# A change to a kernel

A Trainium2 kernel in raw Bass. Each change is traced through the code before it is run; then its result is given, and at the end why.

## The inputs

From the reference program:

~~~python
kernel_name = 'mk_adaln_d1_jaxref_r8_f9248b'
_drawn_inputs = setup_inputs
def setup_inputs(seed: int=0):
    np.random.seed(seed)
    _w = jnp.asarray
    def _L0_attn_setup():
        import jax, jax.numpy as jnp
        import numpy as np
        D_MODEL, D_QKV, N_HEADS = (128, 64, 16)
        key = jax.random.key(seed)
        k_x, k_qkv, k_out = jax.random.split(key, 3)
        X = jax.random.normal(k_x, (2, 256, D_MODEL), dtype=jnp.float32)
        W_qkv = jax.random.normal(k_qkv, (D_MODEL, 3 * D_QKV * N_HEADS), dtype=jnp.float32) * D_MODEL ** (-0.5)
        W_out = jax.random.normal(k_out, (D_QKV * N_HEADS, D_MODEL), dtype=jnp.float32) * (D_QKV * N_HEADS) ** (-0.5)
        return {'X': X, 'W_qkv': W_qkv, 'W_out': W_out}
    _L0_attn_in = _L0_attn_setup()
    def _L0_ffn_setup():
        import jax, jax.numpy as jnp
        import numpy as np
        E = 8
        TOP_K = 2
        DIM = 128
        HID = 256
        key = jax.random.key(seed)
        k1, k2, k3, k4, k5 = jax.random.split(key, 5)
        s = 0.02
        x = jax.random.normal(k1, (2, 256, DIM), dtype=jnp.float32)
        Wg = jax.random.normal(k2, (DIM, E), dtype=jnp.float32) * s
        W1 = jax.random.normal(k3, (E, DIM, HID), dtype=jnp.float32) * s
        W2 = jax.random.normal(k4, (E, DIM, HID), dtype=jnp.float32) * s
        W3 = jax.random.normal(k5, (E, HID, DIM), dtype=jnp.float32) * s
        return {'x': x, 'Wg': Wg, 'W1': W1, 'W2': W2, 'W3': W3}
    _L0_ffn_in = _L0_ffn_setup()
    _L0_c = _w((lambda *s: np.random.randn(*s).astype(np.float32) * 0.05)(1, 128))
    _L0_wmod = _w((lambda *s: np.random.randn(*s).astype(np.float32) * 0.05)(128, 6 * 128) * 128 ** (-0.5))
    _d = {'L0_attn_X': _L0_attn_in['X'], 'L0_attn_W_qkv': _L0_attn_in['W_qkv'], 'L0_attn_W_out': _L0_attn_in['W_out'], 'L0_ffn_Wg': _L0_ffn_in['Wg'], 'L0_ffn_W1': _L0_ffn_in['W1'], 'L0_ffn_W2': _L0_ffn_in['W2'], 'L0_ffn_W3': _L0_ffn_in['W3'], 'L0_c': _L0_c, 'L0_wmod': _L0_wmod}
    _x0 = _d['L0_attn_X']
    _d['L0_attn_X'] = jax.random.normal(jax.random.fold_in(jax.random.key(seed), 1), (1, 2048, 128), dtype=_x0.dtype)
    del _x0
    return _d
def setup_inputs(seed=0):
    import zlib
    import numpy as np
    out = dict(_drawn_inputs(seed))
    spreads = {}
    factors = {'L0_ffn_Wg': 8.0, 'L0_ffn_W1': 8.0, 'L0_ffn_W2': 8.0, 'L0_ffn_W3': 8.0}
    for name, (base, spread) in spreads.items():
        noise = np.random.default_rng([zlib.crc32(name.encode()), seed]).standard_normal(out[name].shape)
        drawn = base * np.exp(spread * noise) if base else spread * noise
        out[name] = jnp.asarray(drawn.astype(out[name].dtype))
    for name, factor in factors.items():
        out[name] = (out[name] * factor).astype(out[name].dtype)
    return out
~~~

## The kernel

This version passes the check below. Parts that the changes do not touch are left out, as marked.

~~~python
from contextlib import ExitStack
import concourse.bass as bass
from concourse import mybir
F32 = mybir.dt.float32
F32R = mybir.dt.float32r
ALU = mybir.AluOpType
ACT = mybir.ActivationFunctionType
AX_X = mybir.AxisListType.X
P = 128
BANK = 512
HEADS = 16
DH = 64
EPS = 1e-5
NEVER = -3.0e38
TOP = 0.25
DVE_KTS = (11, 15)
POOL_ADDS = {kt: max(n, 1) for n, kt in enumerate(kt for kt in range(16) if kt not in DVE_KTS)}
POOL_PER_HALF = max(POOL_ADDS.values())
PT_RING = 4
RING = 3
NCHUNK = 4
KT = 16
STEPS = 2 * KT
DEN_AT = 3
OUT_AT = 11
PROJ_AT = (0, 2, 5, 7)
LAST_OUT_AT = 8
BACK_AT, NORM_AT, TURNED_AT, LOGITS_AT = 25, 28, 29, 30
SPLIT_AT = 12
TURN_AT = 30
MAX_FILLS = 4 * KT
MAX_BLOCKS = (0,) * 9 + (3, 4, 2, 3, 4, 4, 4) + (2, 2, 4, 3, 3, 3, 3, 3, 3, 3, 3, 3, 3, 2, 0, 0)
# ... lines 33 to 48 left out
def layer(nc, X, W_qkv, W_out, Wg, W1, W2, W3, C, Wmod, out):
    tokens, D = X.shape[1], X.shape[2]
    E, _, HID = W1.shape
    TT = tokens // P
    HH = HID // P
    PAIRS = HEADS // 2
    assert D == P and tokens == NCHUNK * BANK and HEADS * DH == W_out.shape[0] and HH == 2 and TT == KT
    FILLS_MOD, FILLS_LN = 1, TT // 4
    FILLS_PREP = NCHUNK + MAX_FILLS + 1
    def head_work(i, par, t):
        begins = isinstance(i, int) and i == 0
        ends = isinstance(i, int) and i == PAIRS - 1
        half = 2 * par + t // KT
        work = aux_work(t, not (ends and par == 1), not (begins and half == 0), half in (0, 3) and not (ends and half == 3))
        if ends and par == 1:
            work += {KT + LAST_OUT_AT: [("output", 0), ("output", 1)], BACK_AT: [("back", 0), ("back", 1)],
                     TURNED_AT: [("turned", 0), ("turned", 1)], LOGITS_AT: [("logits", 0)]}.get(t, [])
        return work
    FILLS_FIRST = sum(len(head_work(0, par, t)) for par in range(2) for t in range(STEPS))
    FILLS_TURN = sum(len(head_work(1, par, t)) for par in range(2) for t in range(STEPS))
    PROLOGUE = FILLS_MOD + FILLS_LN + FILLS_PREP
    def turn_fills(i):
        if isinstance(i, int) and i == 0:
            return PROLOGUE
        return PROLOGUE + FILLS_FIRST - FILLS_TURN + FILLS_TURN * i
    LAST = turn_fills(PAIRS - 1) + sum(len(head_work(PAIRS - 1, par, t)) for par in range(2) for t in range(STEPS))
    HALF_TILES = TT // 2
    ctx = ExitStack()
    with ctx:
        def sb(name, shape, dt=F32):
            return ctx.enter_context(nc.sbuf_tensor(name, shape, dt))
        def sem(name):
            return ctx.enter_context(nc.semaphore(name))
        x = sb("x", [P, TT, D])
        hT = sb("hT", [P, tokens])
        khl = [sb(f"khl{n}", [P, tokens], F32R) for n in range(2)]
        kh1 = [sb(f"kh1{n}", [DH + 1, tokens], F32R) for n in range(2)]
        qhh = [sb(f"qhh{n}", [P, tokens], F32R) for n in range(2)]
        qlm = [sb(f"qlm{n}", [DH + 1, tokens], F32R) for n in range(2)]
        v_h = [sb(f"v_h{n}", [P, KT, DH]) for n in range(2)]
        probs = sb("probs", [P, PT_RING, 2 * BANK])
        w_qkv = probs[:, 0:3, :].rearrange("p a b -> p (a b)")
        sum_pool = sb("sum_pool", [P, 2 * BANK])
        sum_dve = sb("sum_dve", [P, 2 * BANK])
        attn = sb("attn", [P, NCHUNK, BANK])
        y = sb("y", [P, tokens])
        rden = sb("rden", [P, BANK])
        w_head = [sb(f"w_head{n}", [P, 2 * DH]) for n in range(2)]
        wo_pair = sb("wo_pair", [P, 2, D])
        wmod = sb("wmod", [P, 6 * D])
        den = wmod[:, 0:BANK]
        ident = sb("ident", [P, P])
# ... lines 101 to 103 left out
        mods = sb("mods", [P, 8])
        modt = sb("modt", [P, 8])
        gb_row = sb("gb_row", [P, D])
        gb_tmp = sb("gb_tmp", [P, 2 * D])
        rank = sb("rank", [P, TT, E])
        stats = sb("stats", [P, TT, 6])
        mv = sb("mv", [P, TT, 2])
        rstd, var, std = sb("rstd", [P, TT]), sb("var", [P, TT]), sb("std", [P, TT])
        xn = sb("xn", [P, 4, D])
        max4 = sb("max4", [P, KT, NCHUNK])
        maxq = sb("maxq", [P, KT])
        neg_max = sb("neg_max", [KT, P], F32R)
        score = ctx.enter_context(nc.psum_tensor("score", [P, RING, BANK], F32))
        out_acc = ctx.enter_context(nc.psum_tensor("out_acc", [P, 2, BANK], F32))
        aux = ctx.enter_context(nc.psum_tensor("aux", [P, RING, BANK], F32))
        with nc.sbuf_tensor("v_all", [P, HEADS, KT * DH], F32) as v_all:
            pass
        with nc.sbuf_tensor("w1_w2", [P, 2, E, HID], F32) as w1_w2:
            pass
        h_high, h_low = sb("h_high", [P, tokens], F32R), sb("h_low", [P, tokens], F32R)
        w_lows = [sb(f"w_low{n}", [P, E * HID], F32R) for n in range(2)]
        w_highs = [khl[0], qhh[0]]
# ... lines 126 to 134 left out
        def ring_fill(k, moved):
            return aux[:, k % RING, :], k + moved - RING + 1 if k >= RING else moved, k + moved + 1
        def late_fill(k):
            return (aux, score)[k % 2][:, 2, :], LAST + max(k - 1, 0), LAST + k + 1
        modulation_in, x_in, w_qkv_in = sem("modulation_in"), sem("x_in"), sem("w_qkv_in")
        w_head_in = [sem("w_head_in0"), sem("w_head_in1")]
        v_in, wo_in, row_in, ffn_in = sem("v_in"), sem("wo_in"), sem("row_in"), sem("ffn_in")
        consts = sem("consts")
# ... lines 143 to 146 left out
        tile_ok = sem("tile_ok")
        fill = sem("fill")
        freed = sem("freed")
        v_fill = sem("v_fill")
        v_ok = sem("v_ok")
        high_ok = sem("high_ok")
        max_ok = sem("max_ok")
        scored = sem("scored")
        expd = sem("expd")
# ... lines 156 to 170 left out
        h_high_ok = sem("h_high_ok")
        h_low_ok = sem("h_low_ok")
# ... lines 173 to 178 left out
        def pair_loop(eng, body):
            body(0)
            with eng.Fori(1, PAIRS - 1) as i:
                body(i)
            body(PAIRS - 1)
        def chunk_loop(eng, body):
            body(0)
            body(1)
            with eng.Fori(2, NCHUNK) as j:
                body(j)
        def is_number(j, block_number, n):
            return isinstance(j, int) and block_number == n
        def is_first(i):
            return isinstance(i, int) and i == 0
        def is_last(i):
            return isinstance(i, int) and i == PAIRS - 1
        @block.sync
        def _(sp):
# ... lines 197 to 202 left out
            def max_row(n):
                sp.dma_start(qlm[n][DH:DH + 1, :].bitcast(F32), neg_max[:, :].bitcast(F32)
                             ).then_inc(row_in, 16)
# ... lines 206 to 209 left out
            def body(i):
                k, moved = 0, turn_fills(i)
                for par in range(2):
# ... lines 213 to 223 left out
                    for t in range(STEPS):
                        k += len(head_work(i, par, t))
                        if par == 0 and t == OUT_AT:
                            sp.wait_ge(freed, k + moved)
                            for s in range(2):
                                for n in range(2):
# ... lines 230 to 232 left out
                    if not (is_last(i) and par == 1):
                        sp.wait_ge(freed, k + moved)
                        max_row(nxt)
            pair_loop(sp, body)
            sp.wait_ge(v_in, 16 * HEADS)
            sp.dma_start(wg_sb, Wg).then_inc(ffn_in, 16)
            sp.dma_start(w1_w2[:, 0, :, :], W1.rearrange("e c n -> c e n")).then_inc(ffn_in, 16)
            sp.dma_start(w1_w2[:, 1, :, :], W2.rearrange("e c n -> c e n")).then_inc(ffn_in, 16)
            sp.dma_start(w3_sb, W3.rearrange("e (h p) c -> p (e h) c", p=P)).then_inc(ffn_in, 16)
            out_chunks = out[0].rearrange("(j t p) c -> j p t c", p=P, t=4)
            def store(j):
                sp.wait_ge(moe_ok, E * j + E)
                sp.dma_start(out_chunks[bass.ds(j, 1), :, :, :].rearrange("j p t c -> (j p) t c"), moe
                             ).then_inc(stored, 16)
            chunk_loop(sp, store)
            sp.wait_ge(stored, 16 * NCHUNK)
        @block.gpsimd
        def _(pool):
            pool.memset(ones[:, :], 1.0).then_inc(consts, 1)
            pool.memset(ident[:, :], 0.0).then_inc(consts, 1)
            for e in range(E):
                pool.memset(rank[:, :, e], float(E - e)).then_inc(consts, 1)
# ... lines 255 to 274 left out
        def _(act):
            act.wait_ge(modulation_in, 32)
            act.activation(silu_c[:, 1:2], silu_c[:, 0:1], ACT.Exp, scale=-1.0).then_inc(exp_c, 1)
            act.wait_ge(var_ok, 1)
            act.sqrt(std[:, :], var[:, :]).then_inc(std_ok, 1)
            def high_parts(n, c, k, moved):
                cols = slice(c * BANK, (c + 1) * BANK)
                act.wait_ge(fill, k + moved + 1)
                act.copy(qhh[n][0:DH, cols], aux[0:DH, k % RING, :])
                act.copy(qhh[n][DH:P, cols], aux[0:DH, k % RING, :])
                act.copy(kh1[n][0:DH, cols], aux[DH:P, k % RING, :])
                act.copy(khl[n][0:DH, cols], aux[DH:P, k % RING, :]).then_inc(high_ok, 1)
            for c in range(NCHUNK):
                high_parts(0, c, FILLS_MOD + FILLS_LN + c, 0)
            for n in range(2 * TT):
                t, g = divmod(n, 2)
                act.wait_ge(v_fill, n + 1)
                act.copy(v_all[:, 8 * g:8 * g + 8, DH * t:DH * (t + 1)],
                         score[:, n % RING, :].rearrange("p (h d) -> p h d", d=DH)).then_inc(v_ok, 1)
            def slot_free(i, half, kt):
                if is_first(i) and half == 0 and kt < PT_RING:
                    return
                act.wait_ge(pv_ok, 64 * i + 16 * half + kt - PT_RING + 1)
                old, before = (kt - PT_RING, 4 * i + half) if kt >= PT_RING else (kt - PT_RING + KT, 4 * i + half - 1)
                if old in POOL_ADDS:
                    act.wait_ge(pool_sum, POOL_PER_HALF * before + POOL_ADDS[old])
                else:
                    act.wait_ge(dve_sum, len(DVE_KTS) * before + DVE_KTS.index(old) + 1)
            def body(i):
                k, moved = 0, turn_fills(i)
                for par in range(2):
                    for t in range(STEPS):
                        for c in range(2):
                            act.wait_ge(scored, 128 * i + 64 * par + 2 * t + c + 1)
                            if c == 0:
                                slot_free(i, 2 * par + t // KT, t % KT)
# ... lines 311 to 314 left out
                            if what == "project":
                                high_parts(1 - par, n, k, moved)
                            k += 1
                        if is_last(i) and par == 1:
                            if 0 <= t - SPLIT_AT < 2 * NCHUNK:
                                weights_high(t - SPLIT_AT)
                            if t == NORM_AT - 1:
# ... lines 322 to 327 left out
            def weights_high(n):
                cols = slice(BANK * (n % 4), BANK * (n % 4 + 1))
                act.wait_ge(ffn_in, 64)
                whole = w1_w2[:, n // 4, :, :].rearrange("p e n -> p (e n)")
                act.copy(w_highs[n // 4][:, cols], whole[:, cols]).then_inc(w_high_ok, 1)
            def tokens_high(c, done):
                cols = slice(BANK * c, BANK * (c + 1))
                act.wait_ge(freed, done)
                act.copy(h_high[:, cols], hT[:, cols]).then_inc(h_high_ok, 1)
            def root(f):
                tiles = slice(HALF_TILES * f, HALF_TILES * (f + 1))
                act.wait_ge(var_ok, 2 + f)
                act.sqrt(std[:, tiles], var[:, tiles]).then_inc(std_ok, 1)
            def exp_logits(f):
                tiles = slice(HALF_TILES * f, HALF_TILES * (f + 1))
                act.wait_ge(logits_ok, 1 + f)
                act.activation(wt2[:, tiles], dlt[:, tiles], ACT.Exp).then_inc(exp_ok, 1)
# ... lines 345 to 361 left out
        def _(dve):
            did = [0]
            def link(ins):
                did[0] += 1
                ins.then_inc(dve_did, 1)
                dve.wait_ge(dve_did, did[0])
            def normalise(t, to):
                dve.tensor_scalar(to, x[:, t, :], mv[:, t, 0:1], rstd[:, t:t + 1],
                                  ALU.subtract, ALU.mult).then_inc(tile_ok, 1)
            def variances(t0, t1):
                for t in range(t0, t1 - 1):
                    dve.bn_stats(stats[:, t, :], x[:, t, :])
                link(dve.bn_stats(stats[:, t1 - 1, :], x[:, t1 - 1, :]))
                for t in range(t0, t1 - 1):
                    dve.bn_aggr(mv[:, t, :], stats[:, t, :])
                link(dve.bn_aggr(mv[:, t1 - 1, :], stats[:, t1 - 1, :]))
                dve.tensor_scalar_add(var[:, t0:t1], mv[:, t0:t1, 1], EPS).then_inc(var_ok, 1)
            def inverse_roots(t0, t1, n):
                r, s, v = (a[:, t0:t1] for a in (rstd, std, var))
                dve.wait_ge(std_ok, n)
                link(dve.reciprocal(r, s))
                link(dve.tensor_tensor(s, r, r, ALU.mult))
                link(dve.tensor_tensor(s, s, v, ALU.mult))
                link(dve.tensor_scalar(s, s, -0.5, 1.5, ALU.mult, ALU.add))
                link(dve.tensor_tensor(r, r, s, ALU.mult))
            def modulate(c, place, shift, scale):
                bank, _, filled = place
                dve.wait_ge(fill, filled)
                dve.tensor_scalar(hT[:, c * BANK:(c + 1) * BANK], bank, mods[:, scale:scale + 1],
                                  mods[:, shift:shift + 1], ALU.mult, ALU.add).then_inc(freed, 1)
            def floor_gate(gate, tmp, size):
                link(dve.scalar_tensor_tensor(out=size, in0=gate, scalar=-1.0, in1=gate, op0=ALU.mult, op1=ALU.max))
                link(dve.tensor_scalar(tmp, gate, 0.0, 2.0, ALU.is_ge, ALU.mult))
                link(dve.tensor_scalar(size, size, TOP, None, ALU.max))
                link(dve.scalar_tensor_tensor(out=gate, in0=tmp, scalar=-1.0, in1=size, op0=ALU.add, op1=ALU.mult))
# ... lines 397 to 401 left out
            link(dve.tensor_tensor(silu_c[:, 1:2], silu_c[:, 0:1], silu_c[:, 3:4], ALU.mult))
            dve.wait_ge(consts, 1)
            dve.tensor_scalar(c_wide[:, :], ones[:, :], silu_c[:, 1:2], None, ALU.mult).then_inc(silu_c_ok, 1)
            dve.wait_ge(x_in, 16)
            variances(0, TT)
            inverse_roots(0, TT, 1)
            for t in range(4):
                normalise(t, xn[:, t, :])
            dve.wait_ge(fill, 1)
            dve.tensor_copy(mods[:, 0:5], aux[:, 0, 0:5])
            dve.tensor_copy(gb_row[:, :], aux[:, 0, P:2 * P]).then_inc(freed, 1)
            dve.wait_ge(freed, 1)
            dve.tensor_scalar_add(mods[:, 1:2], mods[:, 1:2], 1.0)
            dve.tensor_scalar_add(mods[:, 4:5], mods[:, 4:5], 1.0)
            floor_gate(mods[:, 2:3], modt[:, 0:1], modt[:, 1:2])
            floor_gate(gb_row[:, :], gb_tmp[:, 0:D], gb_tmp[:, D:2 * D])
            k = FILLS_MOD
            for q in range(NCHUNK):
                modulate(q, ring_fill(k + q, 0), 0, 1)
                for t in range(4 * (q + 1), min(4 * (q + 2), TT)):
                    normalise(t, xn[:, t % 4, :])
            k += FILLS_LN
            dve.memset(y[:, :], 0.0)
            def split(n, c, k, chunks):
                cols = slice(c * BANK, (c + 1) * BANK)
                dve.wait_ge(high_ok, chunks)
                dve.tensor_tensor(qlm[n][0:DH, cols], aux[0:DH, k % RING, :], qhh[n][0:DH, cols].bitcast(F32),
                                  ALU.subtract)
                dve.tensor_tensor(khl[n][DH:P, cols], aux[DH:P, k % RING, :], khl[n][0:DH, cols].bitcast(F32),
                                  ALU.subtract).then_inc(freed, 1)
            def block_max(m, k, moved):
                tile, c = divmod(m, NCHUNK)
                dve.wait_ge(fill, k + moved + 1)
                dve.tensor_reduce(max4[:, tile, c:c + 1], aux[:, k % RING, :], AX_X, ALU.max).then_inc(freed, 1)
                if m == MAX_FILLS - 1:
                    dve.wait_ge(freed, k + moved + 1)
                    dve.tensor_reduce(maxq[:, :], max4[:, :, :], AX_X, ALU.max).then_inc(max_ok, 1)
            def negative_rows(k, moved, heads):
                dve.wait_ge(fill, k + moved + 1)
                if heads is not None:
                    dve.wait_ge(row_in, 16 * heads)
                dve.tensor_scalar(neg_max[:, :], aux[0:KT, k % RING, 0:P], -1.0, None, ALU.mult).then_inc(freed, 1)
            for c in range(NCHUNK):
                split(0, c, k, c + 1)
                k += 1
            for m in range(MAX_FILLS):
                block_max(m, k, 0)
                k += 1
            negative_rows(k, 0, None)
            def add_step(i, half, kt):
                n = len(DVE_KTS) * (4 * i + half) + DVE_KTS.index(kt)
                dve.wait_ge(expd, 128 * i + 32 * half + 2 * kt + 2)
                if kt == DVE_KTS[0]:
                    if not (is_first(i) and half == 0):
                        dve.wait_ge(sums_ok, 4 * i + half)
                    dve.tensor_copy(sum_dve[:, :], probs[:, kt % PT_RING, :]).then_inc(dve_sum, 1)
                else:
                    dve.wait_ge(dve_sum, n)
                    dve.tensor_tensor(sum_dve[:, :], sum_dve[:, :], probs[:, kt % PT_RING, :], ALU.add
                                      ).then_inc(dve_sum, 1)
            def add_pool(halves):
                dve.wait_ge(pool_sum, POOL_PER_HALF * halves)
                dve.wait_ge(dve_sum, len(DVE_KTS) * halves)
                dve.tensor_tensor(sum_dve[:, :], sum_dve[:, :], sum_pool[:, :], ALU.add).then_inc(sums_ok, 1)
            def take_sums(place):
                bank, _, filled = place
                dve.wait_ge(fill, filled)
                dve.tensor_copy(den, bank).then_inc(freed, 1)
            def divide(halves, half, part, taken):
                odd, f = divmod(half, 2)
                if part < 4:
                    if part == 0:
                        dve.wait_ge(freed, taken)
                    cols = slice(part * P, (part + 1) * P)
                    dve.reciprocal(rden[:, cols], den[:, cols]).then_inc(inverted, 1)
                elif part == 4:
                    dve.wait_ge(inverted, 4 * halves)
                    dve.wait_ge(pv_ok, 16 * halves)
                    lower = 2 * f + 1 if odd else 2 * f
                    dve.tensor_tensor(attn[0:DH, lower, :], out_acc[0:DH, f, :], rden[0:DH, :], ALU.mult)
                else:
                    upper = 2 * f if odd else 2 * f + 1
                    dve.tensor_tensor(attn[DH:P, upper, :], out_acc[DH:P, f, :], rden[DH:P, :], ALU.mult
                                      ).then_inc(normed, 1)
            def add_output(c, place):
                bank, _, filled = place
                cols = slice(c * BANK, (c + 1) * BANK)
                dve.wait_ge(fill, filled)
                dve.tensor_tensor(y[:, cols], y[:, cols], bank, ALU.add).then_inc(freed, 1)
            def gate_output(f, done):
                dve.wait_ge(freed, done)
                for c in (2 * f, 2 * f + 1):
                    cols = slice(c * BANK, (c + 1) * BANK)
                    dve.tensor_scalar(y[:, cols], y[:, cols], mods[:, 2:3], None, ALU.mult).then_inc(tile_ok, 1)
            def residual(c, place):
                bank, _, filled = place
                dve.wait_ge(fill, filled)
                rows = x[:, 4 * c:4 * c + 4, :].rearrange("p t c -> p (t c)")
                dve.tensor_tensor(rows, rows, bank, ALU.add).then_inc(freed, 1)
            def second_variances(f, done):
                dve.wait_ge(freed, done)
                variances(HALF_TILES * f, HALF_TILES * (f + 1))
            def second_norm(f, n0, n1):
                if n0 == 0:
                    inverse_roots(HALF_TILES * f, HALF_TILES * (f + 1), 2 + f)
                for n in range(n0, n1):
                    normalise(HALF_TILES * f + n, xn2[:, n, :])
            def weights_low(n):
                cols = slice(BANK * (n % 4), BANK * (n % 4 + 1))
                dve.wait_ge(w_high_ok, n + 1)
                whole = w1_w2[:, n // 4, :, :].rearrange("p e n -> p (e n)")
                dve.tensor_tensor(w_lows[n // 4][:, cols], whole[:, cols], w_highs[n // 4][:, cols].bitcast(F32), ALU.subtract
                                  ).then_inc(w_low_ok, 1)
            def tokens_low(c):
                cols = slice(BANK * c, BANK * (c + 1))
                dve.wait_ge(h_high_ok, c + 1)
                dve.tensor_tensor(h_low[:, cols], hT[:, cols], h_high[:, cols].bitcast(F32), ALU.subtract
                                  ).then_inc(h_low_ok, 1)
            def scale_w3():
                dve.wait_ge(ffn_in, 64)
                dve.tensor_tensor(w3_sb, w3_sb, gb_row[:, :].rearrange("p (o n) -> p o n", o=1)
                                  .to_broadcast([P, E * HH, D]), ALU.mult).then_inc(weights_ok, 1)
            def wide(column):
                return column.rearrange("p (t o) -> p t o", o=1).to_broadcast([P, HALF_TILES, E])
            def choose(f, logits, top, hot):
                tiles = slice(HALF_TILES * f, HALF_TILES * (f + 1))
                link(dve.tensor_reduce(top[:, tiles], logits[:, tiles, :], AX_X, ALU.max))
                link(dve.tensor_tensor(key[:, tiles, :], logits[:, tiles, :], wide(top[:, tiles]), ALU.is_equal))
                link(dve.tensor_tensor(key[:, tiles, :], key[:, tiles, :], rank[:, tiles, :], ALU.mult))
                link(dve.tensor_reduce(pick[:, tiles], key[:, tiles, :], AX_X, ALU.max))
                link(dve.tensor_tensor(hot[:, tiles, :], rank[:, tiles, :], wide(pick[:, tiles]), ALU.is_equal))
            def choose_first(f, place):
                bank, _, filled = place
                tiles = slice(HALF_TILES * f, HALF_TILES * (f + 1))
                dve.wait_ge(fill, filled)
                dve.tensor_copy(lg[:, tiles, :].rearrange("p t e -> p (t e)"), bank[:, 0:HALF_TILES * E]
                                ).then_inc(freed, 1)
                dve.wait_ge(freed, filled)
                dve.wait_ge(consts, 3 + E)
                choose(f, lg, top1, hot1)
            def choose_second(f):
                tiles = slice(HALF_TILES * f, HALF_TILES * (f + 1))
                link(dve.scalar_tensor_tensor(out=lg2[:, tiles, :], in0=hot1[:, tiles, :], scalar=NEVER,
                                              in1=lg[:, tiles, :], op0=ALU.mult, op1=ALU.add))
                choose(f, lg2, top2, hot2)
                dve.tensor_tensor(dlt[:, tiles], top2[:, tiles], top1[:, tiles], ALU.subtract).then_inc(logits_ok, 1)
# ... lines 548 to 558 left out
            def body(i):
                k, moved = 0, turn_fills(i)
                for par in range(2):
                    for t in range(STEPS):
# ... lines 563 to 592 left out
                            k += 1
                        if prior and not (is_last(i) and half == 3) and 1 <= kt - DEN_AT <= 6:
                            divide(4 * i + half, (half - 1) % 4, kt - DEN_AT - 1, taken)
                        if is_last(i) and half == 2 and 0 <= t - SPLIT_AT - 1 < 2 * NCHUNK:
                            weights_low(t - SPLIT_AT - 1)
                        if not (is_last(i) and half == 3):
                            continue
# ... lines 600 to 617 left out
            def late(n):
                if n == 0:
                    add_step(PAIRS - 1, 3, KT - 1)
                elif n == 1:
                    add_pool(4 * PAIRS)
                elif n == 3:
                    take_sums(late_fill(0))
                    for part in (0, 1):
                        divide(4 * PAIRS, 3, part, LAST + 1)
                elif n in (4, 5):
                    for part in (2 * n - 6, 2 * n - 5):
                        divide(4 * PAIRS, 3, part, LAST + 1)
                elif n == 9:
                    for c in range(2):
                        add_output(2 + c, late_fill(1 + c))
                elif n == 10:
                    gate_output(1, LAST + 3)
                elif n == 12:
                    for c in range(2):
                        residual(2 + c, late_fill(3 + c))
                elif n == 14:
                    second_variances(1, LAST + 5)
                elif n == 16:
                    second_norm(1, 0, 4)
                elif n == 17:
                    second_norm(1, 4, HALF_TILES)
                elif n in (19, 20):
                    modulate(2 + n - 19, late_fill(5 + n - 19), 3, 4)
                elif n == 22:
                    choose_first(1, late_fill(7))
                elif n == 23:
                    choose_second(1)
                elif n == 24:
                    for c in range(2):
                        tokens_low(2 + c)
                elif n == 25:
                    expert_weights(1)
            def combine(j):
                def begin():
                    if not is_first(j):
                        dve.wait_ge(stored, 16 * j)
                    dve.wait_ge(weights_ok, 2 if isinstance(j, int) else 3)
                    dve.tensor_copy(moe, x[:, bass.ds(4 * j, 4), :]).then_inc(chunk_ok, 1)
                    dve.tensor_copy(comb_j, comb[:, bass.ds(4 * j, 4), :]).then_inc(chunk_ok, 1)
                    dve.wait_ge(chunk_ok, 2 * j + 2)
# ... lines 663 to 687 left out
        def _(pe):
            pe.wait_ge(modulation_in, 32)
            pe.wait_ge(silu_c_ok, 1)
            for n in range(6):
                pe.matmul(aux[:, 0, n:n + 1], wmod[:, n * D:(n + 1) * D], silu_c[:, 1:2], start=True, stop=True)
            pe.matmul(aux[:, 0, P:2 * P], c_wide[:, :], wmod[:, 5 * D:6 * D], start=True, stop=True).then_inc(fill, 1)
            def bank_free(k, moved=0):
                if k >= RING:
                    pe.wait_ge(freed, k + moved - RING + 1)
                elif k == 0:
                    pe.wait_ge(freed, moved)
            def turn_tiles(k, ready, tile):
                for q in range(TT // 4):
                    bank_free(k)
                    for t in range(4):
                        pe.wait_ge(tile_ok, ready(4 * q + t))
                        mm = pe.transpose(aux[:, k % RING, P * t:P * (t + 1)], tile(4 * q + t), ident[:, :])
                    mm.then_inc(fill, 1)
                    k += 1
            pe.wait_ge(consts, 3 + E)
            k = FILLS_MOD
            turn_tiles(k, lambda t: t + 1, lambda t: xn[:, t % 4, :])
            k += FILLS_LN
            pe.wait_ge(w_qkv_in, 16)
            pe.wait_ge(freed, k)
            w_v = w_qkv.rearrange("p (h j d) -> p j h d", j=3, d=DH)[:, 2, :, :]
            def all_v(t, g):
                n = 2 * t + g
                if n >= RING:
                    pe.wait_ge(v_ok, n - RING + 1)
                pe.matmul(score[:, n % RING, :].rearrange("p (h d) -> p h d", d=DH),
                          hT[:, P * t:P * (t + 1)], w_v[:, 8 * g:8 * g + 8, :], start=True, stop=True
                          ).then_inc(v_fill, 1)
            def project(n, c, k, moved):
                bank_free(k, moved)
                pe.matmul(aux[:, k % RING, :], w_head[n][:, :], hT[:, c * BANK:(c + 1) * BANK], start=True, stop=True
                          ).then_inc(fill, 1)
            def query_scores(n, m, k, moved):
                tile, c = divmod(m, NCHUNK)
                bank_free(k, moved)
                if m == 0:
                    pe.wait_ge(freed, k + moved)
                pe.matmul(aux[:, k % RING, :], qhh[n][:, P * tile:P * (tile + 1)], khl[n][:, c * BANK:(c + 1) * BANK],
                          start=True, stop=True).then_inc(fill, 1)
            def turn_maxima(k, moved, heads):
                bank_free(k, moved)
                pe.wait_ge(max_ok, heads)
                pe.transpose(aux[0:KT, k % RING, 0:P], maxq[:, :], ident[:, :]).then_inc(fill, 1)
            pe.wait_ge(w_head_in[0], 16)
            for c in range(NCHUNK):
                project(0, c, k, 0)
                k += 1
            for m in range(MAX_FILLS):
                if m % 2 == 0:
                    all_v(*divmod(m // 2, 2))
# ... lines 743 to 745 left out
            def scores(i, par, t, c):
# ... lines 747 to 749 left out
                if is_first(i) and n < 2:
                    pe.wait_ge(v_ok, 2 * TT - 1 + n)
                if t == 0 and c == 0:
                    pe.wait_ge(row_in, 16 * (2 * i + par + 1))
# ... lines 754 to 773 left out
            def sum_keys(halves, odd, place):
                bank, free, _ = place
                pe.wait_ge(freed, free)
                pe.wait_ge(sums_ok, halves)
                for c in range(2):
                    mm = pe.matmul(bank[DH * c:DH * (c + 1), :], ones[:, 0:DH],
                                   sum_dve[:, BANK * (c ^ odd):BANK * ((c ^ odd) + 1)], start=True, stop=True)
                mm.then_inc(fill, 1)
            def project_out(f, n, place, halves, pairs):
                bank, free, _ = place
                pe.wait_ge(freed, free)
                if n == 0:
                    pe.wait_ge(normed, halves)
                    pe.wait_ge(wo_in, 64 * pairs)
                pe.matmul(bank, wo_pair[:, n, :], attn[:, 2 * f + n, :], start=True, stop=True).then_inc(fill, 1)
            READY = [TT + (2 + HALF_TILES) * f for f in range(2)]
            def back(f, n, place):
                bank, free, _ = place
                pe.wait_ge(freed, free)
                pe.wait_ge(tile_ok, READY[f] + n + 1)
                c = 2 * f + n
                for t in range(4):
                    mm = pe.transpose(bank[:, P * t:P * (t + 1)], y[:, c * BANK + P * t:c * BANK + P * (t + 1)],
                                      ident[:, :])
                mm.then_inc(fill, 1)
            def turned(f, n, place):
                bank, free, _ = place
                pe.wait_ge(freed, free)
                for t in range(4):
                    pe.wait_ge(tile_ok, READY[f] + 2 + 4 * n + t + 1)
                    mm = pe.transpose(bank[:, P * t:P * (t + 1)], xn2[:, 4 * n + t, :], ident[:, :])
                mm.then_inc(fill, 1)
            def gate_logits(f, place):
# ... lines 807 to 810 left out
                for t in range(HALF_TILES):
                    tile = HALF_TILES * f + t
                    mm = pe.matmul(bank[:, E * t:E * (t + 1)], hT[:, P * tile:P * (tile + 1)], wg_sb,
                                   start=True, stop=True)
                mm.then_inc(fill, 1)
            def auxiliary(i, par, t, what, n, k, moved):
                half = 2 * par + t // KT
                if what == "project":
                    if n == 0:
                        pe.wait_ge(w_head_in[1 - par], 16 * (i + par + 1))
                    project(1 - par, n, k, moved)
                elif what == "sums":
                    sum_keys(4 * i + half, ((half - 1) % 4) // 2, ring_fill(k, moved))
# ... lines 824 to 859 left out
            def late(n):
                if n == 3:
                    sum_keys(4 * PAIRS, 1, late_fill(0))
                elif n == 8:
                    for c in range(2):
                        project_out(1, c, late_fill(1 + c), 4 * PAIRS, PAIRS)
                elif n == 11:
                    for c in range(2):
                        back(1, c, late_fill(3 + c))
                elif n in (18, 19):
                    turned(1, n - 18, late_fill(5 + n - 18))
                elif n == 21:
                    gate_logits(1, late_fill(7))
            def experts(j):
                def down(e):
# ... lines 875 to 881 left out
                    for t in range(4):
                        for h in range(HH):
                            mm = pe.matmul(out_acc[:, e % 2, P * t:P * (t + 1)], up[:, e % 2, h, P * t:P * (t + 1)],
                                           w3_sb[:, HH * e + h, :], start=(h == 0), stop=(h == HH - 1))
                    mm.then_inc(down_ok, 1)
                for b in range(E * HH):
                    e, h = divmod(b, HH)
                    if not (is_first(j) and b < 2):
                        pe.wait_ge(up_ok, E * HH * j + b - 1)
                    if b == 0:
                        pe.wait_ge(h_low_ok, j + 1 if isinstance(j, int) else NCHUNK)
                    tokens = bass.ds(BANK * j, BANK)
                    units = slice(P * b, P * (b + 1))
                    for n, o in enumerate((score, aux)):
                        pe.matmul(o[:, b % 2, :], w_highs[n][:, units], h_high[:, tokens], start=True, stop=False)
                        pe.matmul(o[:, b % 2, :], w_highs[n][:, units], h_low[:, tokens], start=False, stop=False)
                        mm = pe.matmul(o[:, b % 2, :], w_lows[n][:, units], h_high[:, tokens],
                                       start=False, stop=True)
                    mm.then_inc(hg_ok, 1)
                    if isinstance(j, int):
                        late(E * HH * j + b)
# ... lines 903 to 906 left out
INPUTS = ["L0_attn_X", "L0_attn_W_qkv", "L0_attn_W_out", "L0_ffn_Wg", "L0_ffn_W1", "L0_ffn_W2", "L0_ffn_W3",
          "L0_c", "L0_wmod"]
def kernel(**inputs):
# ... lines 910 to 914 left out
    for name in INPUTS:
# ... lines 916 to 920 left out
        args.append(nc.dram_tensor(name + "_dram", a.shape, mybir.dt.from_np(a.dtype), kind="ExternalInput").ap())
    out = nc.dram_tensor("out_dram", inputs["L0_attn_X"].shape, F32, kind="ExternalOutput").ap()
# ... lines 923 to 926 left out
~~~

## The check

Each version is built for the chip and then run in the instruction-level simulator with its race detector on. The run must end, and the outputs must be finite and agree with the reference within bounds. A version can fail by a data race, a semaphore race, a deadlock, NaN or inf, wrong values, a read of memory that it has not written, or a refusal by the build. The simulator fills memory that was never written with NaN and refuses most reads of bytes that still belong to an earlier tile.

## Change 1, to the kernel above

~~~diff
--- before.py
+++ after.py
@@ -26,6 +26,7 @@
 PROJ_AT = (0, 2, 5, 7)
 LAST_OUT_AT = 8
 BACK_AT, NORM_AT, TURNED_AT, LOGITS_AT = 25, 28, 29, 30
+SPLIT_HEAD_AT = 22
 SPLIT_AT = 12
 TURN_AT = 30
 MAX_FILLS = 4 * KT
@@ -67,6 +68,9 @@
     FILLS_FIRST = sum(len(head_work(0, par, t)) for par in range(2) for t in range(STEPS))
     FILLS_TURN = sum(len(head_work(1, par, t)) for par in range(2) for t in range(STEPS))
     PROLOGUE = FILLS_MOD + FILLS_LN + FILLS_PREP
+    TURNED = [FILLS_MOD + max(2 * c - 1, 0) for c in range(NCHUNK)]
+    PROJECTED = [FILLS_MOD + min(2 * c + 2, 2 * NCHUNK - 1) for c in range(NCHUNK)]
+    assert sorted(TURNED + PROJECTED) == list(range(FILLS_MOD, FILLS_MOD + 2 * NCHUNK))
     def turn_fills(i):
         if isinstance(i, int) and i == 0:
             return PROLOGUE
@@ -79,7 +83,11 @@
             return ctx.enter_context(nc.sbuf_tensor(name, shape, dt))
         def sem(name):
             return ctx.enter_context(nc.semaphore(name))
+        with nc.sbuf_tensor("a_high", [P, tokens], F32R) as a_high:
+            pass
         x = sb("x", [P, TT, D])
+        with nc.sbuf_tensor("a_low", [P, tokens], F32R) as a_low:
+            pass
         hT = sb("hT", [P, tokens])
         khl = [sb(f"khl{n}", [P, tokens], F32R) for n in range(2)]
         kh1 = [sb(f"kh1{n}", [DH + 1, tokens], F32R) for n in range(2)]
@@ -88,12 +96,16 @@
         v_h = [sb(f"v_h{n}", [P, KT, DH]) for n in range(2)]
         probs = sb("probs", [P, PT_RING, 2 * BANK])
         w_qkv = probs[:, 0:3, :].rearrange("p a b -> p (a b)")
+        w_v = w_qkv.rearrange("p (h j d) -> p j h d", j=3, d=DH)[:, 2, :, :]
         sum_pool = sb("sum_pool", [P, 2 * BANK])
         sum_dve = sb("sum_dve", [P, 2 * BANK])
+        with nc.sbuf_tensor("w_v_parts", [P, 2, HEADS * DH], F32R) as w_v_parts:
+            pass
         attn = sb("attn", [P, NCHUNK, BANK])
         y = sb("y", [P, tokens])
         rden = sb("rden", [P, BANK])
         w_head = [sb(f"w_head{n}", [P, 2 * DH]) for n in range(2)]
+        w_head_high, w_head_low = (sb(f"w_head_{part}", [P, 2 * DH], F32R) for part in ("high", "low"))
         wo_pair = sb("wo_pair", [P, 2, D])
         wmod = sb("wmod", [P, 6 * D])
         den = wmod[:, 0:BANK]
@@ -109,7 +121,7 @@
         stats = sb("stats", [P, TT, 6])
         mv = sb("mv", [P, TT, 2])
         rstd, var, std = sb("rstd", [P, TT]), sb("var", [P, TT]), sb("std", [P, TT])
-        xn = sb("xn", [P, 4, D])
+        xn = sum_dve[:, :].rearrange("p (t n) -> p t n", n=D)
         max4 = sb("max4", [P, KT, NCHUNK])
         maxq = sb("maxq", [P, KT])
         neg_max = sb("neg_max", [KT, P], F32R)
@@ -149,6 +161,10 @@
         freed = sem("freed")
         v_fill = sem("v_fill")
         v_ok = sem("v_ok")
+        wv_high_ok = sem("wv_high_ok")
+        wv_low_ok = sem("wv_low_ok")
+        wh_high_ok = sem("wh_high_ok")
+        wh_low_ok = sem("wh_low_ok")
         high_ok = sem("high_ok")
         max_ok = sem("max_ok")
         scored = sem("scored")
@@ -236,6 +252,8 @@
             pair_loop(sp, body)
             sp.wait_ge(v_in, 16 * HEADS)
             sp.dma_start(wg_sb, Wg).then_inc(ffn_in, 16)
+            sp.wait_ge(wh_low_ok, HEADS)
+            sp.dma_start(x[:, :, :], X[0].rearrange("(t p) c -> p t c", p=P)).then_inc(x_in, 16)
             sp.dma_start(w1_w2[:, 0, :, :], W1.rearrange("e c n -> c e n")).then_inc(ffn_in, 16)
             sp.dma_start(w1_w2[:, 1, :, :], W2.rearrange("e c n -> c e n")).then_inc(ffn_in, 16)
             sp.dma_start(w3_sb, W3.rearrange("e (h p) c -> p (e h) c", p=P)).then_inc(ffn_in, 16)
@@ -284,8 +302,22 @@
                 act.copy(qhh[n][DH:P, cols], aux[0:DH, k % RING, :])
                 act.copy(kh1[n][0:DH, cols], aux[DH:P, k % RING, :])
                 act.copy(khl[n][0:DH, cols], aux[DH:P, k % RING, :]).then_inc(high_ok, 1)
-            for c in range(NCHUNK):
-                high_parts(0, c, FILLS_MOD + FILLS_LN + c, 0)
+            def head_weights_high(n):
+                act.copy(w_head_high[:, :], w_head[n][:, :]).then_inc(wh_high_ok, 1)
+            act.wait_ge(w_head_in[0], 16)
+            head_weights_high(0)
+            for c in range(NCHUNK + 1):
+                if c < NCHUNK:
+                    cols = slice(c * BANK, (c + 1) * BANK)
+                    act.wait_ge(freed, TURNED[c] + 1)
+                    act.copy(a_high[:, cols], hT[:, cols]).then_inc(h_high_ok, 1)
+                if c > 0:
+                    high_parts(0, c - 1, PROJECTED[c - 1], 0)
+                if c == 1:
+                    act.wait_ge(w_qkv_in, 16)
+                    act.copy(w_v_parts[:, 0, :].rearrange("p (h d) -> p h d", d=DH), w_v).then_inc(wv_high_ok, 1)
+            act.wait_ge(w_head_in[1], 16)
+            head_weights_high(1)
             for n in range(2 * TT):
                 t, g = divmod(n, 2)
                 act.wait_ge(v_fill, n + 1)
@@ -315,6 +347,9 @@
                             if what == "project":
                                 high_parts(1 - par, n, k, moved)
                             k += 1
+                        if not is_last(i) and t == SPLIT_HEAD_AT:
+                            act.wait_ge(w_head_in[par], 16 * (i + 2))
+                            head_weights_high(par)
                         if is_last(i) and par == 1:
                             if 0 <= t - SPLIT_AT < 2 * NCHUNK:
                                 weights_high(t - SPLIT_AT)
@@ -405,23 +440,14 @@
             dve.wait_ge(x_in, 16)
             variances(0, TT)
             inverse_roots(0, TT, 1)
-            for t in range(4):
+            for t in range(HALF_TILES):
                 normalise(t, xn[:, t, :])
             dve.wait_ge(fill, 1)
             dve.tensor_copy(mods[:, 0:5], aux[:, 0, 0:5])
             dve.tensor_copy(gb_row[:, :], aux[:, 0, P:2 * P]).then_inc(freed, 1)
             dve.wait_ge(freed, 1)
             dve.tensor_scalar_add(mods[:, 1:2], mods[:, 1:2], 1.0)
-            dve.tensor_scalar_add(mods[:, 4:5], mods[:, 4:5], 1.0)
-            floor_gate(mods[:, 2:3], modt[:, 0:1], modt[:, 1:2])
-            floor_gate(gb_row[:, :], gb_tmp[:, 0:D], gb_tmp[:, D:2 * D])
-            k = FILLS_MOD
-            for q in range(NCHUNK):
-                modulate(q, ring_fill(k + q, 0), 0, 1)
-                for t in range(4 * (q + 1), min(4 * (q + 2), TT)):
-                    normalise(t, xn[:, t % 4, :])
-            k += FILLS_LN
-            dve.memset(y[:, :], 0.0)
+            link(dve.tensor_scalar_add(mods[:, 4:5], mods[:, 4:5], 1.0))
             def split(n, c, k, chunks):
                 cols = slice(c * BANK, (c + 1) * BANK)
                 dve.wait_ge(high_ok, chunks)
@@ -441,13 +467,37 @@
                 if heads is not None:
                     dve.wait_ge(row_in, 16 * heads)
                 dve.tensor_scalar(neg_max[:, :], aux[0:KT, k % RING, 0:P], -1.0, None, ALU.mult).then_inc(freed, 1)
-            for c in range(NCHUNK):
-                split(0, c, k, c + 1)
-                k += 1
+            def head_weights_low(n, heads):
+                dve.wait_ge(wh_high_ok, heads)
+                dve.tensor_tensor(w_head_low[:, :], w_head[n][:, :], w_head_high[:, :].bitcast(F32), ALU.subtract
+                                  ).then_inc(wh_low_ok, 1)
+            head_weights_low(0, 1)
+            for c in range(NCHUNK + 1):
+                if c < NCHUNK:
+                    modulate(c, ring_fill(TURNED[c], 0), 0, 1)
+                    for t in range(4 * (c + 2), min(4 * (c + 3), TT)):
+                        normalise(t, xn[:, t % HALF_TILES, :])
+                if c < NCHUNK:
+                    cols = slice(c * BANK, (c + 1) * BANK)
+                    dve.wait_ge(h_high_ok, c + 1)
+                    dve.tensor_tensor(a_low[:, cols], hT[:, cols], a_high[:, cols].bitcast(F32), ALU.subtract
+                                      ).then_inc(h_low_ok, 1)
+                if c > 0:
+                    split(0, c - 1, PROJECTED[c - 1], c)
+                if c == 2:
+                    dve.wait_ge(wv_high_ok, 1)
+                    dve.tensor_tensor(w_v_parts[:, 1, :].rearrange("p (h d) -> p h d", d=DH), w_v,
+                                      w_v_parts[:, 0, :].bitcast(F32).rearrange("p (h d) -> p h d", d=DH),
+                                      ALU.subtract).then_inc(wv_low_ok, 1)
+            head_weights_low(1, 2)
+            k = FILLS_MOD + FILLS_LN + NCHUNK
             for m in range(MAX_FILLS):
                 block_max(m, k, 0)
                 k += 1
             negative_rows(k, 0, None)
+            floor_gate(mods[:, 2:3], modt[:, 0:1], modt[:, 1:2])
+            floor_gate(gb_row[:, :], gb_tmp[:, 0:D], gb_tmp[:, D:2 * D])
+            link(dve.memset(y[:, :], 0.0))
             def add_step(i, half, kt):
                 n = len(DVE_KTS) * (4 * i + half) + DVE_KTS.index(kt)
                 dve.wait_ge(expd, 128 * i + 32 * half + 2 * kt + 2)
@@ -496,6 +546,7 @@
             def residual(c, place):
                 bank, _, filled = place
                 dve.wait_ge(fill, filled)
+                dve.wait_ge(x_in, 32)
                 rows = x[:, 4 * c:4 * c + 4, :].rearrange("p t c -> p (t c)")
                 dve.tensor_tensor(rows, rows, bank, ALU.add).then_inc(freed, 1)
             def second_variances(f, done):
@@ -514,7 +565,7 @@
                                   ).then_inc(w_low_ok, 1)
             def tokens_low(c):
                 cols = slice(BANK * c, BANK * (c + 1))
-                dve.wait_ge(h_high_ok, c + 1)
+                dve.wait_ge(h_high_ok, NCHUNK + c + 1)
                 dve.tensor_tensor(h_low[:, cols], hT[:, cols], h_high[:, cols].bitcast(F32), ALU.subtract
                                   ).then_inc(h_low_ok, 1)
             def scale_w3():
@@ -593,6 +644,8 @@
                             k += 1
                         if prior and not (is_last(i) and half == 3) and 1 <= kt - DEN_AT <= 6:
                             divide(4 * i + half, (half - 1) % 4, kt - DEN_AT - 1, taken)
+                        if not is_last(i) and t == SPLIT_HEAD_AT:
+                            head_weights_low(par, 2 * i + par + 3)
                         if is_last(i) and half == 2 and 0 <= t - SPLIT_AT - 1 < 2 * NCHUNK:
                             weights_low(t - SPLIT_AT - 1)
                         if not (is_last(i) and half == 3):
@@ -696,32 +749,30 @@
                     pe.wait_ge(freed, k + moved - RING + 1)
                 elif k == 0:
                     pe.wait_ge(freed, moved)
-            def turn_tiles(k, ready, tile):
-                for q in range(TT // 4):
-                    bank_free(k)
-                    for t in range(4):
-                        pe.wait_ge(tile_ok, ready(4 * q + t))
-                        mm = pe.transpose(aux[:, k % RING, P * t:P * (t + 1)], tile(4 * q + t), ident[:, :])
-                    mm.then_inc(fill, 1)
-                    k += 1
-            pe.wait_ge(consts, 3 + E)
-            k = FILLS_MOD
-            turn_tiles(k, lambda t: t + 1, lambda t: xn[:, t % 4, :])
-            k += FILLS_LN
-            pe.wait_ge(w_qkv_in, 16)
-            pe.wait_ge(freed, k)
-            w_v = w_qkv.rearrange("p (h j d) -> p j h d", j=3, d=DH)[:, 2, :, :]
+            def turn_chunk(q):
+                bank_free(TURNED[q])
+                for t in range(4 * q, 4 * q + 4):
+                    pe.wait_ge(tile_ok, t + 1)
+                    mm = pe.transpose(aux[:, TURNED[q] % RING, P * (t % 4):P * (t % 4 + 1)], xn[:, t % HALF_TILES, :],
+                                      ident[:, :])
+                mm.then_inc(fill, 1)
+            def three_products(o, still, still_cols, moving, moving_cols):
+                pe.matmul(o, still[0][:, still_cols], moving[0][:, moving_cols], start=True, stop=False)
+                pe.matmul(o, still[0][:, still_cols], moving[1][:, moving_cols], start=False, stop=False)
+                return pe.matmul(o, still[1][:, still_cols], moving[0][:, moving_cols], start=False, stop=True)
             def all_v(t, g):
                 n = 2 * t + g
                 if n >= RING:
                     pe.wait_ge(v_ok, n - RING + 1)
-                pe.matmul(score[:, n % RING, :].rearrange("p (h d) -> p h d", d=DH),
-                          hT[:, P * t:P * (t + 1)], w_v[:, 8 * g:8 * g + 8, :], start=True, stop=True
-                          ).then_inc(v_fill, 1)
+                if n == 0:
+                    pe.wait_ge(wv_low_ok, 1)
+                three_products(score[:, n % RING, :], (a_high, a_low), slice(P * t, P * (t + 1)),
+                               (w_v_parts[:, 0, :], w_v_parts[:, 1, :]), slice(BANK * g, BANK * (g + 1))
+                               ).then_inc(v_fill, 1)
             def project(n, c, k, moved):
                 bank_free(k, moved)
-                pe.matmul(aux[:, k % RING, :], w_head[n][:, :], hT[:, c * BANK:(c + 1) * BANK], start=True, stop=True
-                          ).then_inc(fill, 1)
+                three_products(aux[:, k % RING, :], (w_head_high, w_head_low), slice(0, 2 * DH),
+                               (a_high, a_low), slice(c * BANK, (c + 1) * BANK)).then_inc(fill, 1)
             def query_scores(n, m, k, moved):
                 tile, c = divmod(m, NCHUNK)
                 bank_free(k, moved)
@@ -733,10 +784,16 @@
                 bank_free(k, moved)
                 pe.wait_ge(max_ok, heads)
                 pe.transpose(aux[0:KT, k % RING, 0:P], maxq[:, :], ident[:, :]).then_inc(fill, 1)
-            pe.wait_ge(w_head_in[0], 16)
-            for c in range(NCHUNK):
-                project(0, c, k, 0)
-                k += 1
+            pe.wait_ge(consts, 3 + E)
+            for c in range(NCHUNK + 1):
+                if c < NCHUNK:
+                    turn_chunk(c)
+                if c > 0:
+                    if c == 1:
+                        pe.wait_ge(wh_low_ok, 1)
+                    pe.wait_ge(h_low_ok, c)
+                    project(0, c - 1, PROJECTED[c - 1], 0)
+            k = FILLS_MOD + 2 * NCHUNK
             for m in range(MAX_FILLS):
                 if m % 2 == 0:
                     all_v(*divmod(m // 2, 2))
@@ -817,7 +874,7 @@
                 half = 2 * par + t // KT
                 if what == "project":
                     if n == 0:
-                        pe.wait_ge(w_head_in[1 - par], 16 * (i + par + 1))
+                        pe.wait_ge(wh_low_ok, 2 * i + par + 2)
                     project(1 - par, n, k, moved)
                 elif what == "sums":
                     sum_keys(4 * i + half, ((half - 1) % 4) // 2, ring_fill(k, moved))
@@ -889,14 +946,11 @@
                     if not (is_first(j) and b < 2):
                         pe.wait_ge(up_ok, E * HH * j + b - 1)
                     if b == 0:
-                        pe.wait_ge(h_low_ok, j + 1 if isinstance(j, int) else NCHUNK)
+                        pe.wait_ge(h_low_ok, NCHUNK + (j + 1 if isinstance(j, int) else NCHUNK))
                     tokens = bass.ds(BANK * j, BANK)
                     units = slice(P * b, P * (b + 1))
                     for n, o in enumerate((score, aux)):
-                        pe.matmul(o[:, b % 2, :], w_highs[n][:, units], h_high[:, tokens], start=True, stop=False)
-                        pe.matmul(o[:, b % 2, :], w_highs[n][:, units], h_low[:, tokens], start=False, stop=False)
-                        mm = pe.matmul(o[:, b % 2, :], w_lows[n][:, units], h_high[:, tokens],
-                                       start=False, stop=True)
+                        mm = three_products(o[:, b % 2, :], (w_highs[n], w_lows[n]), units, (h_high, h_low), tokens)
                     mm.then_inc(hg_ok, 1)
                     if isinstance(j, int):
                         late(E * HH * j + b)
~~~

### Trace

1. The diff in order.
 - Constants `SPLIT_HEAD_AT`, `TURNED`, `PROJECTED`.
 - Aliases: `a_high` opened and closed just before `x`, `a_low` before `hT`, `w_v_parts` before `attn`. `w_v` is hoisted, `w_head_high/low` are added, and `xn` becomes a view of `sum_dve`.
 - Four semaphores are added: `wv_high_ok`, `wv_low_ok`, `wh_high_ok`, `wh_low_ok`.
 - SP: `x` is reloaded after `wh_low_ok` 16; `x_in` reaches 32.
 - ACT: high copies of activations, V weights and head weights, plus a step at t=22.
 - DVE: low parts, reordered prologue, `floor_gate` and the `y` memset moved later, `x_in` 32 in `residual`, shifted `h_high_ok`.
 - PE: interleaved turns and projections, `three_products`, shifted `h_low_ok`, project waits on `wh_low_ok`.

2. Space and aliases. `w_head_high` and `w_head_low` cost 1 KiB each per partition; dropping `xn` frees 4·128·4 = 2 KiB. The net is zero. `a_high` is 2048·4 = 8 KiB, the size of `x` (16·128·4). `a_low` matches `hT`, and `w_v_parts` (2·1024·4) matches `attn` (4·512·4). Each closes before its partner opens, the form already used by `v_all`, so no third tensor is covered.

3. Fill numbering. `TURNED` = [1,2,4,6] and `PROJECTED` = [3,5,7,8]. PE issues turn0(1), turn1(2), project0(3), turn2(4), project1(5), turn3(6), project2(7), project3(8): ascending. DVE releases modulation (`freed` 1), then modulate0 (2), modulate1 (3), split0 (4), modulate2 (5), split1 (6), modulate3 (7), split2 (8), split3 (9). The orders match. `bank_free(3)` needs `freed` 1, `bank_free(8)` needs 6, which is the release of fill 5 in the same bank 2. Both sides then continue at k=9.

4. Can the prologue deadlock? DVE normalises eight tiles, so turns 0 and 1 have `tile_ok` 8. ACT at c=0 waits `freed` 2, copies chunk 0, then at c=1 waits 3 and copies chunk 1. DVE's a_low0 waits `h_high_ok` 1, and project0 waits `h_low_ok` 1 and `wh_low_ok` 1. ACT's `high_parts` waits `fill` 4, met by project0; split0 follows. At c=2, ACT waits `freed` 5, supplied by modulate2, which needs `fill` 5 and only `bank_free(4)` = 2 with `tile_ok` 12. At c=4 project3 needs `h_low_ok` 4. No cycle appears.

5. Does `a_high` destroy live `x`? Chunk c covers tiles 4c to 4c+3. ACT writes after `freed` TURNED[c]+1, after modulate c, which waited on transposes needing `tile_ok` 4c+4. Those normalisations are complete, and the `bn_stats` reads precede them through `link`. Chunk 3 needs `freed` 7, after `tile_ok` 16. Ordered.

6. Does `a_low` destroy live `hT`? The subtraction's in0 and output are the same bytes at the same positions, after ACT has read the chunk (`h_high_ok`). Later readers of first-layer `hT` are gone: `all_v` and `project` take the split parts. The second `modulate` rewrites `hT` in the final par 1, when `head_work` passes no projection, and its `fill` wait lies behind the last one.

7. `xn` in `sum_dve`: tile 8 reuses slot 0 after modulate0, which waited `fill` 2, hence chunk 0's transposes. Tiles 12 to 15 follow modulate1 likewise. The first `sum_dve` copy in `add_step` waits for `expd`, far past turn3.

8. V weights. ACT waits `w_qkv_in` 16, DVE waits `wv_high_ok`, PE waits `wv_low_ok`. Columns 512g to 512g+511 of the flattened (h d) are heads 8g to 8g+7, as before. The removed `pe.wait_ge(freed, k)` guarded all of `hT`; `h_low_ok` 4 now covers both parts. `probs` is overwritten by exponentials only after a score, which waits on `row_in`, behind DVE's later releases. `attn` is first written after `pv_ok` 16, behind every V matmul on PE. The Trainium skill's tensor engine page says matmuls start and complete in program order.

9. Head weights. `wh_high_ok` and `wh_low_ok` reach 2 in the prologue; block (i, par) raises them to 2i+par+3. The project in (0,0) waits 2, in (0,1) waits 3, in (7,0) waits 16, produced in (6,1). Is `w_head_high` overwritten while projections read it? `MAX_BLOCKS` is zero through t=8 and its first query scores need all earlier releases, so the projections (PROJ_AT up to 7) precede t=22; ACT has waited on their fills, DVE on `high_ok`. In the prologue, ACT passes `fill` 9 before `head_weights_high(1)`.

10. When does SP load the head weights? ACT waits `w_head_in[par]` ≥ 16(i+2) within block (i, par); the issuing lines are left out. The buffer for that parity has been projected one block earlier, so a load at the block's start fits. A load issued one block later would hang. The printed lines show no such fault. Reuse of `w_head` stays ordered: its split precedes `wh_low_ok`, then the projection, `fill`, `freed` and SP.

11. Can the reload of `x` overtake the last projection's read of `a_high`? `wh_low_ok` 16 arrives in (6,1), whereas head 15 is projected in (7,0), so that wait alone is insufficient. But SP reaches it only after `pair_loop`; in (7,0) it executes `sp.wait_ge(freed, k + moved)` with all of par 0's fills counted. Head 15's splits are in that count, so every `a_high` read is finished. `residual` then waits `x_in` 32; the first DVE wait on 16 is ordered before the second DMA through `freed`. SP's final par-1 body skips the closing wait, so the load need not wait for `residual`.

12. DVE moves. `link` on the `mods[4]` addition stands between the `mods` writes and `modulate`. The skill's vector page warns that same-engine read-after-write needs a semaphore or an intervening op; the link supplies the semaphore, with the `mods[1]` addition ahead of it. `floor_gate` runs before `gate_output` and `scale_w3`; `y` is cleared before `add_output`, through a link.

13. Operands and values. Every product of `three_products` has F32R on both sides, written through F32R names by ACT or DVE. `start=True` comes first, then two accumulating matmuls in one bank, with no other open group there. high·high + high·low + low·high drops only low·low, the form already used for the experts. `tokens_low` waits 5 to 8, experts wait `h_low_ok` 5, 6 and, in the loop, 8: consistent.

14. Weighing. The riskiest new access is the DMA over `a_high`; SP's `freed` wait closing (7,0) orders it. What remains open is the unprinted head-weight issue point and the numerical margin of routing. The printed lines predict a pass.

Verdict before the run: it passes the check (chance of passing: 83 in 100).

### Result

The version passed the check.

## Why change 1 passed

A near version failed with a data race:

~~~text
RaceCondition: Single-core race (core 0)
READ(mods) without proper synchronization with prior op WRITE(mods) which is DVE instruction #55, but this READ is only synchronized with DVE instructions through #54.
Prior Instruction I-3119 : DVE TensorScalarPtr wait:S[freed]>=1 out=[dt.float32@mods_set+1:[[8, 128], [1, 1]]] in=[dt.float32@mods_set+1:[[8, 128], [1, 1]], 1] op0=AluOpType.add reverse0=False op1=AluOpType.bypass reverse1=False apply_transpose=False is_tensor_scalar_addr=False is_scalar_tensor_tensor=False is_tensor_tensor_scan=False negate_second_output=False 
[cut]
~~~

From that version to this one:

~~~diff
--- before.py
+++ after.py
@@ -448,5 +448,5 @@
             dve.wait_ge(freed, 1)
             dve.tensor_scalar_add(mods[:, 1:2], mods[:, 1:2], 1.0)
-            dve.tensor_scalar_add(mods[:, 4:5], mods[:, 4:5], 1.0)
+            link(dve.tensor_scalar_add(mods[:, 4:5], mods[:, 4:5], 1.0))
             def split(n, c, k, chunks):
                 cols = slice(c * BANK, (c + 1) * BANK)
~~~

The riskiest place is the hand-over of `mods` inside DVE. Before the change, `floor_gate`, whose operations are all wrapped in `link`, ran between the two additions to `mods` and the first `modulate`; its waits on `dve_did` covered those additions. The change moves both `floor_gate` calls behind `negative_rows`, so that cover is gone.

The replacement is `link(dve.tensor_scalar_add(mods[:, 4:5], mods[:, 4:5], 1.0))`. Its wait on `dve_did` covers this addition and the one to `mods[:, 1:2]` issued just before it.

The near version lacks only that `link`. Its message names the write as DVE #55, at `mods_set+1` with `wait:S[freed]>=1`, which is the addition to `mods[:, 1:2]`; the reader was ordered only through #54. The reader is cut off; likely it is `modulate(0, ...)`, which takes `mods[:, scale:scale + 1]` with `scale` = 1.

The deciding rule behind the message: a DVE read needs a wait or an explicit drain covering the earlier DVE write. The Trainium skill's vector engine page agrees that such a read needs a semaphore, but also reports that one intervening DVE operation removed the stale read on trn2. Here the other addition and `head_weights_low(0, 1)` intervene, so stale data on a chip is not shown (not run).

The trace in hindsight. The forecast was right. Step 12 decided it: it found the `link` between the `mods` writes and `modulate`, though without noting that the moved `floor_gate` had been the earlier cover.

Step 2 is false: "`w_head_high` and `w_head_low` cost 1 KiB each per partition" and "The net is zero". Each is `[P, 2 * DH]`, 128·4 = 512 bytes, together 1 KiB; dropping `xn` frees 2 KiB, so 1 KiB is saved.

Step 6 is too broad in "The second `modulate` rewrites `hT` in the final par 1": chunks 2 and 3 are rewritten by `late(19)` and `late(20)`, after the pair loop, which is later still and leaves its conclusion standing.

Steps 6, 9, 10 and 11 rest partly on left-out lines (`aux_work`, loop bodies, the head-weight load). The pass settles for the simulator step 10's possible hang and step 14's routing margin at the tested inputs.

To carry over. When a change moves a block of self-waiting DVE operations later, check which earlier DVE writes were ordered only by its waits, and that a semaphore wait or an explicit drain still covers each before its next DVE read.
